# A change to a kernel

A Trainium2 kernel in raw Bass. Each change is traced through the code before it is run; then its result is given, and at the end why.

## The inputs

The reference program's inputs, by name, type and shape:

~~~text
L0_attn_x: float32 [8, 512, 128]
L0_attn_W1q: float32 [128, 128]
L0_attn_b1q: float32 [128]
L0_attn_W2q: float32 [128, 128]
L0_attn_b2q: float32 [128]
L0_attn_W1k: float32 [128, 128]
L0_attn_b1k: float32 [128]
L0_attn_W2k: float32 [128, 128]
L0_attn_b2k: float32 [128]
L0_attn_W1v: float32 [128, 128]
L0_attn_b1v: float32 [128]
L0_attn_W2v: float32 [128, 128]
L0_attn_b2v: float32 [128]
L0_attn_ln_w: float32 [128]
L0_attn_ln_b: float32 [128]
L0_ffn_w_gate: float32 [352, 128]
L0_ffn_w_up: float32 [352, 128]
L0_ffn_w_down: float32 [128, 352]
L1_attn_Wq: float32 [128, 1024]
L1_attn_bq: float32 [1024]
L1_attn_Wk: float32 [128, 64]
L1_attn_bk: float32 [64]
L1_attn_Wv: float32 [128, 64]
L1_attn_bv: float32 [64]
L1_attn_Wo: float32 [1024, 128]
L1_attn_bo: float32 [128]
L1_ffn_Wg: float32 [128, 8]
L1_ffn_bg: float32 [8]
L1_ffn_W1: float32 [8, 128, 512]
L1_ffn_b1: float32 [8, 512]
L1_ffn_W2: float32 [8, 512, 128]
L1_ffn_b2: float32 [8, 128]
~~~

## The kernel

This version passes the check below. Parts that the changes do not touch are left out, as marked.

~~~python
from contextlib import ExitStack
import numpy as np
import concourse.bass as bass
from concourse import mybir
F32 = mybir.dt.float32
F32R = mybir.dt.float32r
U32 = mybir.dt.uint32
ALU = mybir.AluOpType
ACT = mybir.ActivationFunctionType
X = mybir.AxisListType.X
P = 128
EPS = 1e-5
BLOCK = 16
FP4_MAX = 6.0
class Ring:
    def __init__(self, banks, order, base=None):
# ... lines 17 to 22 left out
    def at(self, name):
        bank, before = self.place[name]
        return bank, self.base(bank) + before
class Links:
    def __init__(self, engine, semaphore, base):
        self.engine, self.semaphore, self.base, self.count = engine, semaphore, base, 0
# ... lines 29 to 35 left out
def two_layers(nc, a, out):
    NB, S, D = a["L0_attn_x"].shape
    TT = S // P
    I0 = a["L0_ffn_w_gate"].shape[0]
    DK = a["L1_attn_Wk"].shape[1]
    H = a["L1_attn_Wq"].shape[1] // DK
    E = a["L1_ffn_Wg"].shape[1]
    HID = a["L1_ffn_W1"].shape[2]
    HC = HID // P
    IC = -(-I0 // P)
    IW = [min(P, I0 - P * c) for c in range(IC)]
    NBI, NBD = I0 // BLOCK, D // BLOCK
    SCALE0 = 1.0 / float(np.sqrt(np.float32(D * 256)))
    SCALE1 = 1.0 / float(np.sqrt(DK))
    assert (D, DK, TT, HC) == (P, 64, 4, 4) and H % 4 == 0
    ATT = H * TT
    STEPS = ATT + E * HC
    LAG = 3
    WIDE = 2
    PARTS = 4
    HEADS = 4
# ... lines 57 to 68 stand in the diff
        return ("o", *divmod(k, TT)) if k < ATT else ("ye", *divmod(k - ATT, HC))
    def step_of(kind, n, c):
        return (TT if kind == "o" else HC) * n + c + (0 if kind == "o" else ATT)
    ADD_AT = {step_of("ye", e, HC - 1) + LAG + 1: e for e in range(E)}
    assert max(ADD_AT) - STEPS < TURN_AT
    BEGIN_AT = {ATT + 2: "xt", ATT + 4: "k", ATT + 6: "v"}
    for h in range(LEAD):
        BEGIN_AT[ATT + 8 + 4 * h] = ("q", h)
    BEGIN_AT[ATT + 22] = ("mt", 0)
    def small_uses(k):
        (h, c), uses = divmod(k, TT), []
        ahead = h + LEAD
        if LEAD < ahead <= H and c == 0:
            uses.append(("mx", ahead - 1, TT - 1))
        if ahead < H:
            uses.append(("q", ahead) if c == 0 else ("mx", ahead, c - 1))
        if c == 1 and h % 2 == 1 and h < H - 1:
            uses.append(("mt", (h + 1) // 2))
        return uses + {1: ["gl"], 11: ["gt"]}.get(k, [])
    def begin_uses(k):
        uses = [BEGIN_AT[k]] if k in BEGIN_AT else []
# ... lines 90 to 96 stand in the diff
            7: [("s0", j) for j in range(TT)], 9: ["o0"], 13: ["xqt"], 15: [("g0", i) for i in range(TT)],
            17: [("u0", 0)], 19: [("u0", 1), ("ht", 0)], 21: [("dn", 0), ("u0", 2), ("ht", 1)],
            23: [("dn", 1), ("u0", 3), ("ht", 2)], 25: [("dn", 2), ("ht", 3)], 27: [("dn", 3)],
        }.get(s, [])
    def pe_order(first, last):
        order = []
        for k in range(STEPS):
# ... lines 104 to 109 stand in the diff
    SMALL = 4
    setup_uses = [("wt", n, c) for n in range(3) for c in range(IC)]
    before_uses = setup_uses + [u for s in range(L0_SLOTS) for u in l0_uses(s)] \
        + [u for k in range(STEPS) for u in begin_uses(k)]
    ring_before = Ring(SMALL, before_uses)
    first_row, per_row, last_row = (Ring(SMALL, pe_order(*which)).total
# ... lines 116 to 123 stand in the diff
    per_row_out = Ring(OUTB, wide_order).total
    scratch_g = nc.dram_tensor("gates_scratch", [E, S], F32, kind="Internal").ap()
    scratch_s = nc.dram_tensor("sums_scratch", [GROUP, S], F32, kind="Internal").ap()
    scratch_r = nc.dram_tensor("inverse_scratch", [GROUP, S], F32, kind="Internal").ap()
    ctx = ExitStack()
    with ctx:
        def sb(name, shape, dt=F32):
            return ctx.enter_context(nc.sbuf_tensor(name, shape, dt))
        def sem(name):
            return ctx.enter_context(nc.semaphore(name))
        w1_h, w1_l = sb("w1_h", [P, E, HID], F32R), sb("w1_l", [P, E, HID], F32R)
        w2_h, w2_l = sb("w2_h", [P, E * HC, P], F32R), sb("w2_l", [P, E * HC, P], F32R)
        wq_h, wq_l = sb("wq_h", [P, H, 2, DK], F32R), sb("wq_l", [P, H, 2, DK], F32R)
# ... lines 137 to 139 left out
        wo = sb("wo", [P, H // 2, P])
# ... lines 141 to 143 left out
        b0 = sb("b0", [P, 5])
        b2v_row, lnw_row, lnb_row = sb("b2v_row", [P, P]), sb("lnw_row", [P, P]), sb("lnb_row", [P, P])
        bq, bk = sb("bq", [P, H]), sb("bk", [P, 1])
        bv_row, bg_row = sb("bv_row", [P, DK]), sb("bg_row", [P, E])
        bo = sb("bo", [P, 1])
        b1, b2 = sb("b1", [P, E * HC]), sb("b2", [E, P])
        ident, causal = sb("ident", [P, P]), sb("causal", [P, P])
        earlier = sb("earlier", [P, E, E])
        ARENA = 7
        at = nc.sbuf_base + (-nc.sbuf_base) % 64
# ... lines 154 to 157 left out
        x0t, v0 = over("x0t", [P, S], 0), over("v0", [P, TT, P], 0)
        hid0, s0t, sg = over("hid0", [P, 3, S], 1), over("s0t", [P, TT, S], 1), over("sg", [P, TT, I0], 1)
        qk0, xq, xqt = over("qk0", [P, 2, S], 5), over("xq", [P, S], 5), over("xqt", [P, S], 6)
        hqt = over("hqt", [P, 2, IC, P], 4)
        q_hh, q_lm = sb("q_hh", [P, HEADS, S], F32R), sb("q_lm", [P, HEADS, S], F32R)
        xin, xn = sb("xin", [P, TT, P]), sb("xn", [P, TT, P])
# ... lines 164 to 176 left out
        on = sb("on", [P, H // 4, S])
        inv = sb("inv", [P, 2, S])
        gate_row = sb("gate_row", [P, 2, S])
        acc, yacc = sb("acc", [P, S]), sb("yacc", [P, S])
# ... lines 181 to 186 left out
        gate_t = sb("gate_t", [E, S])
        prod = sb("prod", [P, S])
        bank = [ctx.enter_context(nc.psum_tensor(f"bank{i}", [P, S], F32)) for i in range(8)]
        ps_small, ps_first, ps_out = bank[0:SMALL], bank[4:6], bank[6:8]
        w_small, w_big, x_loaded = sem("w_small"), [sem(f"w_big{i}") for i in range(RAW)], sem("x_loaded")
        w_fp4 = sem("w_fp4")
        consts, ones_set = sem("consts"), sem("ones_set")
        split_h, split_l = sem("split_h"), sem("split_l")
        small_full = [sem(f"small_full{i}") for i in range(SMALL)]
# ... lines 196 to 202 stand in the diff
        qh_done = sem("qh_done")
        m_loaded = [sem(f"m_loaded{i}") for i in range(2)]
        sums_stored, sums_loaded = sem("sums_stored"), sem("sums_loaded")
        inverted, inverse_stored = sem("inverted"), sem("inverse_stored")
        inv_loaded = [sem(f"inv_loaded{i}") for i in range(2)]
        normed = sem("normed")
        logits_ready, gate_exp = sem("logits_ready"), sem("gate_exp")
        gates_done, gates_stored = sem("gates_done"), sem("gates_stored")
        gate_loaded = [sem(f"gate_loaded{i}") for i in range(2)]
        y_ready, stored = sem("y_ready"), sem("stored")
        x1_done, x1_kept = sem("x1_done"), sem("x1_kept")
        x0_done, xq_done = sem("x0_done"), sem("xq_done")
        hq_done = sem("hq_done")
# ... lines 216 to 222 stand in the diff
        for e in range(E):
            pieces += [("w1", e), ("w2", e)]
        w1_dram, w2_dram = a["L1_ffn_W1"], a["L1_ffn_W2"]
        def piece_source(kind, n):
            if kind == "wq":
# ... lines 228 to 239 left out
        def piece_staged(kind, n):
            src = staged(n)
# ... lines 242 to 249 left out
        def read_out(eng, free, ring, name):
            i, before = ring.at(name)
            eng.wait_ge(free[i], before + 1)
# ... lines 253 to 268 left out
        def _(sp):
            def small(dst, src):
                sp.dma_start(dst, src).then_inc(w_small, 16)
            sp.dma_start(xin[:], a["L0_attn_x"][0].rearrange("(i p) d -> p i d", p=P)).then_inc(x_loaded, 16)
            sp.wait_ge(ones_set, 2)
            for stage, src in ((stage_gate, a["L0_ffn_w_gate"]), (stage_up, a["L0_ffn_w_up"])):
                full = P * (IC - 1)
                sp.dma_start(stage[:, 0:full].rearrange("p (c k) -> p c k", c=IC - 1),
                             src[0:full, :].rearrange("(c p) k -> p c k", p=P)).then_inc(w_fp4, 16)
                sp.dma_start(stage[0:IW[-1], full:], src[full:, :]).then_inc(w_fp4, 16)
# ... lines 279 to 296 left out
            for n, (kind, i) in enumerate(pieces):
                if n >= RAW:
                    sp.wait_ge(split_l, n - RAW + 1)
                dst = staged(n)
                if kind == "w2":
                    dst = dst.rearrange("p (c f) -> p c f", c=HC)
                sp.dma_start(dst, piece_source(kind, i)).then_inc(w_big[n % RAW], 16)
            class held:
                @staticmethod
                def wait_ge(semaphore, value):
                    value = value if isinstance(value, int) else sp.snap(sp.to_reg(value))
                    sp.wait_ge(ones_set, 2)
                    sp.wait_ge(semaphore, value)
# ... lines 310 to 318 left out
            def row(b, first, last):
                ring, ring_out = rings(b, first, last)
                def load_inverse(h):
                    held.wait_ge(normed, b * H + max(h - 1, 0))
# ... lines 323 to 329 left out
                for k in range(STEPS):
                    h, c = divmod(k, TT)
                    for use in small_uses(k) + ([] if last else begin_uses(k)):
                        if use[0] == "mt":
                            store_m(ring, use[1])
                        if use == "gt":
# ... lines 336 to 338 left out
                            sp.dma_start(scratch_g, gate_t[:]).then_inc(gates_stored, 16)
                    if k == TURN_AT and not first:
                        store_out(ring, b - 1)
                    if c == 0 and 2 <= h <= H + 1:
                        o = h - 2
                        if o % GROUP == 0:
                            held.wait_ge(sums_loaded, (b * (H // GROUP) + o // GROUP) * 16)
# ... lines 346 to 348 left out
                        if o % GROUP == GROUP - 1:
                            held.wait_ge(sums_stored, (b * H + o + 1) * 16)
                            held.wait_ge(inverted, b * (H // GROUP) + o // GROUP)
                            sp.dma_start(sums[:], scratch_s.rearrange("g (p n) -> (g p) n", p=P // GROUP))\
                              .then_inc(sums_loaded, 16)
                    if c == 1 and h >= 6 and h % GROUP == 2 and h // GROUP <= H // GROUP:
                        g = h // GROUP - 1
                        for i in range(2):
                            held.wait_ge(inv_loaded[i], (b * (H // 2) + g * (GROUP // 2)) * 16)
                        held.wait_ge(inverted, b * (H // GROUP) + g + 1)
                        sp.dma_start(scratch_r.rearrange("g (p n) -> (g p) n", p=P // GROUP), sums[:])\
                          .then_inc(inverse_stored, 16)
                        held.wait_ge(inverse_stored, (b * (H // GROUP) + g + 1) * 16)
# ... lines 362 to 373 left out
                    if k == TURN_AT and not last:
                        held.wait_ge(x1_kept, b + 1)
                        sp.dma_start(xin[:], a["L0_attn_x"][b + 1].rearrange("(i p) d -> p i d", p=P))\
                          .then_inc(x_loaded, 16)
# ... lines 378 to 381 left out
        def _(pool):
# ... lines 383 to 385 left out
            pool.memset(causal[:], 1.0).then_inc(ones_set, 1)
# ... lines 387 to 396 left out
            def row(b, first, last):
                for k in range(STEPS):
                    pool.wait_ge(wide_full, b * STEPS + k + 1)
# ... lines 400 to 403 left out
        def _(act):
            act.wait_ge(w_small, (N_SMALL + 1) * 16)
            def drain(ring, name, then):
                i, n = ring.at(name)
                act.wait_ge(small_full[i], n + 1)
                then(ps_small[i]).then_inc(small_free[i], 1)
            def l0(ring, s):
                if s == 2:
                    drain(ring, "x0t", lambda ps: act.activation(x0t[:], ps[:], ACT.Identity))
                if s == 4:
                    for j, name in enumerate(("hq", "hk", "hv")):
                        drain(ring, name, lambda ps: act.activation(hid0[:, j, :], ps[:], ACT.Gelu, bias=b0[:, j:j + 1]))
                if s == 10:
                    drain(ring, "o0", lambda ps: act.activation(v0[:], ps[:].rearrange("p (i d) -> p i d", i=TT),
                                                                ACT.Identity))
                if s == 14:
                    drain(ring, "xqt", lambda ps: act.activation(xqt[:], ps[:], ACT.Identity))
                if s == 16:
                    for i in range(TT):
                        drain(ring, ("g0", i), lambda ps: act.activation(sg[:, i, :], ps[:, 0:I0], ACT.Silu))
                if s in (20, 22, 24, 26):
                    i = (s - 20) // 2
                    if i >= 2:
                        slot, m = ring.at(("dn", i - 2))
                        act.wait_ge(small_full[slot], m + 1)
                    last = IW[-1]
                    def out_of(ps):
                        act.activation(hqt[:, i % 2, 0:IC - 1, :],
                                       ps[:, 0:(IC - 1) * P].rearrange("p (c t) -> p c t", c=IC - 1), ACT.Identity)
                        return act.activation(hqt[0:last, i % 2, IC - 1, :], ps[0:last, (IC - 1) * P:IC * P],
                                              ACT.Identity)
                    drain(ring, ("ht", i), out_of)
            def round_q(ring, n, h, used):
                i, m = ring.at(("q", h))
                act.wait_ge(small_full[i], m + 1)
# ... lines 439 to 441 left out
            def begin(ring, n, k):
                for use in begin_uses(k):
                    if use == "xt":
                        i, m = ring.at("xt")
                        act.wait_ge(small_full[i], m + 1)
                        act.wait_ge(x_copied, n)
                        act.activation(next_h[:], ps_small[i][:], ACT.Identity).then_inc(xh_done, 1)
                    if use == "k":
                        i, m = ring.at("k")
                        act.wait_ge(small_full[i], m + 1)
# ... lines 452 to 466 left out
            act.activation(wg_h[:], stage_g, ACT.Identity).then_inc(split_h, 1)
            for n in range(3):
                for c in range(IC):
                    i, k = ring_before.at(("wt", n, c))
                    act.wait_ge(small_full[i], k + 1)
# ... lines 472 to 476 left out
                    act.activation(w, ps, ACT.Identity).then_inc(small_free[i], 1)
# ... lines 478 to 485 left out
            def row(b, first, last):
                ring, ring_out = rings(b, first, last)
                for k in range(STEPS):
                    h, c = divmod(k, TT)
                    kind, n, m = job(k)
                    act.wait_ge(first_full, b * STEPS + k + 1)
                    act.wait_ge(second_done, steps_before(b, first, k - PARTS + 1))
                    act.wait_ge(lo_done, steps_before(b, first, k - WIDE + 1))
                    for dst in (part_h[:, k % PARTS, :], wide[:, k % WIDE, :]):
                        if kind == "o":
                            ins = act.activation(dst, ps_first[k % 2][:], ACT.Exp, scale=SCALE1)
                        else:
                            ins = act.activation(dst, ps_first[k % 2][:], ACT.Gelu_apprx_tanh,
                                                 bias=b1[:, HC * n + m:HC * n + m + 1])
                    ins.then_inc(wide_full, 1)
                    if not last:
                        l0(ring, l0_piece(k))
                    for use in small_uses(k):
                        if use[0] == "q":
                            o = use[1] - HEADS
                            round_q(ring, b, use[1], b * STEPS + (step_of("o", o, TT) if o >= 0 else 0))
# ... lines 507 to 510 left out
                        act.activation(gp[:], gp[:], ACT.Exp).then_inc(gate_exp, 1)
                    if c == TT - 1 and 1 <= h <= H:
                        o = h - 1
                        i, _ = ring_out.at(("o", o))
                        act.wait_ge(second_done, b * STEPS + step_of("o", o, TT))
# ... lines 516 to 530 stand in the diff
                peak, scale, inverse = qs[:, 0, 0:blocks], qs[:, 1, 0:blocks], qs[:, 2, 0:blocks]
                link(dve.tensor_reduce(peak, v(src), X, ALU.max, apply_absolute_value=True))
# ... lines 533 to 615 stand in the diff
                dve.scalar_tensor_tensor(q_lm[0:DK, h % HEADS, :], ps_small[i][0:DK, :], bq[0:DK, h:h + 1],
                                         q_hh[0:DK, h % HEADS, :].bitcast(F32), ALU.add, ALU.subtract)\
                   .then_inc(small_free[i], 1)
            def maximum(ring, h, j):
                i, m = ring.at(("mx", h, j))
                dve.wait_ge(small_full[i], m + 1)
                col = TT * (h % 2) + j
                dve.tensor_reduce(mneg[:, (h // 2) % 2, col:col + 1], ps_small[i][:], X, ALU.max, negate=True)\
                   .then_inc(small_free[i], 1)
            def copy_m(ring, n, g):
                i, m = ring.at(("mt", g))
                dve.wait_ge(small_full[i], m + 1)
                dve.wait_ge(m_loaded[g % 2], (n * (H // 4) + g // 2) * 16)
                dve.tensor_copy(mrow[:, g % 2, :], ps_small[i][0:2 * TT, 0:P]).then_inc(small_free[i], 1)
            def begin(ring, n, k, link):
                for use in begin_uses(k):
                    if use == "xt":
                        i, _ = ring.at("xt")
                        dve.wait_ge(xh_done, n + 1)
                        dve.tensor_tensor(next_l[:], ps_small[i][:], next_h[:].bitcast(F32), ALU.subtract)\
                           .then_inc(small_free[i], 1)
                    if use == "k":
                        i, _ = ring.at("k")
                        dve.wait_ge(k_rounded, 2 * n + 2)
                        dve.scalar_tensor_tensor(k_hl[DK:, :], ps_small[i][DK:, :], bk[DK:, 0:1],
                                                 k_hl[DK:, :].bitcast(F32), ALU.add, ALU.subtract)\
                           .then_inc(small_free[i], 1)
                    if use == "v":
                        i, m = ring.at("v")
                        dve.wait_ge(small_full[i], m + 1)
                        dve.tensor_tensor(vf, ps_small[i][:, 0:TT * DK].rearrange("p (i d) -> p i d", i=TT),
                                          bv_row[:].unsqueeze(1).to_broadcast([P, TT, DK]), ALU.add)\
                           .then_inc(small_free[i], 1)
                        dve.wait_ge(small_free[i], m + 1)
# ... lines 650 to 658 left out
            def split(n):
                dve.wait_ge(split_h, n + 2)
                for hi, lo in zip(*piece_parts(*pieces[n])):
                    last = dve.tensor_tensor(lo, piece_staged(pieces[n][0], n), hi.bitcast(F32), ALU.subtract)
                last.then_inc(split_l, 1)
            link = Links(dve, dve_set, 0)
# ... lines 665 to 671 stand in the diff
            dve.tensor_tensor(wv_l[:], stage_v, wv_h[:].bitcast(F32), ALU.subtract)
# ... lines 673 to 683 stand in the diff
                begin(ring_before, 0, k, link)
            read_out(dve, small_free, ring_before, "xt")
            assert link.count == N_BEGIN_LINKS
            def turned(ring, b):
                i, m = ring.at("yt")
                dve.wait_ge(small_full[i], m + 1)
                dve.wait_ge(x1_kept, b + 1)
                dve.tensor_tensor(prod[:].rearrange("p (i d) -> p i d", i=TT),
                                  ps_small[i][:].rearrange("p (i d) -> p i d", i=TT), x1[:], ALU.add)\
                   .then_inc(small_free[i], 1)
            def row(b, first, last):
                ring, ring_out = rings(b, first, last)
                link = Links(dve, dve_l1, b * N_L1_LINKS + N_BEGIN_LINKS)
                link0 = Links(dve, dve_l0, (b + 1) * N_L0_LINKS)
                dve.wait_ge(first_full, b * STEPS)
# ... lines 699 to 701 left out
                def logits():
                    i, n = ring.at("gl")
                    dve.wait_ge(small_full[i], n + 1)
                    dve.tensor_tensor(gp[:], ps_small[i][:, 0:TT * E].rearrange("p (i e) -> p i e", i=TT),
                                      bg_row[:].unsqueeze(1).to_broadcast([P, TT, E]), ALU.add)\
                       .then_inc(small_free[i], 1)
                    dve.wait_ge(small_free[i], n + 1)
                    link(dve.tensor_reduce(gs[:, 0, :], gp[:], X, ALU.max))
                    dve.tensor_tensor(gp[:], gp[:], over_e(gs[:, 0, :]), ALU.subtract).then_inc(logits_ready, 1)
                def gates():
                    dve.wait_ge(gate_exp, b + 1)
# ... lines 713 to 724 stand in the diff
                    link(dve.tensor_tensor(gcmp, gcmp, geq, ALU.add))
                    chosen = gsel[:].rearrange("p i e -> p (i e)")
# ... lines 727 to 732 stand in the diff
                    dve.tensor_tensor(gsel[:], gsel[:], over_e(gs[:, 3, :]), ALU.mult).then_inc(gates_done, 1)
                def copy_gates():
                    i, n = ring.at("gt")
                    dve.wait_ge(small_full[i], n + 1)
                    dve.wait_ge(gates_stored, b * 16)
                    dve.tensor_copy(gate_t[:], ps_small[i][0:E, :]).then_inc(small_free[i], 1)
                def add_expert(link, ring_out, b, e):
                    i, n = ring_out.at(("ye", e))
                    dve.wait_ge(second_done, b * STEPS + step_of("ye", e, HC - 1) + 1)
                    dve.wait_ge(gate_loaded[e % 2], (b * (E // 2) + e // 2 + 1) * 16)
                    if e == 0:
                        dve.tensor_tensor(acc[:], ps_out[i][:], gate_row[:, 0, :], ALU.mult)\
                           .then_inc(out_free[i], 1)
                    else:
                        if e == 1:
                            dve.wait_ge(stored, b * 16)
                        dve.tensor_tensor(prod[:], ps_out[i][:], gate_row[:, e % 2, :], ALU.mult)\
                           .then_inc(out_free[i], 1)
                        dve.wait_ge(out_free[i], n + 1)
                        link(dve.tensor_tensor(acc[:], acc[:], prod[:], ALU.add))
# ... lines 753 to 762 stand in the diff
                        elif use[0] == "mx":
                            maximum(ring, use[1], use[2])
                        elif use[0] == "mt":
                            copy_m(ring, b, use[1])
                        elif use == "gl":
                            logits()
                        elif use == "gt":
                            copy_gates()
                    if k + STEPS in ADD_AT and not first:
                        finish(b - 1)
                    if k in ADD_AT:
                        add_expert(link, ring_out, b, ADD_AT[k])
                    if k == TURN_AT:
                        if not first:
                            turned(ring, b - 1)
                            i, m = ring.at("yt")
                            dve.wait_ge(small_free[i], m + 1)
# ... lines 780 to 787 stand in the diff
                        dve.reciprocal(sums[:], sums[:]).then_inc(inverted, 1)
# ... lines 789 to 809 stand in the diff
            rows_of(dve, row)
        @block.tensor
        def _(pe):
            def into(ring, name, fill):
                i, n = ring.at(name)
                pe.wait_ge(small_free[i], n)
                fill(ps_small[i]).then_inc(small_full[i], 1)
# ... lines 817 to 824 left out
            def l0(ring, n, s):
                if s == 1:
                    pe.wait_ge(x0_done, n + 1)
# ... lines 828 to 858 left out
                if s == 13:
                    pe.wait_ge(xq_done, n + 1)
# ... lines 861 to 866 left out
                if s in (21, 23, 25, 27):
                    i = (s - 21) // 2
                    read_out(pe, small_free, ring, ("ht", i))
                    def down(ps):
                        for c in range(IC):
                            last = pe.matmul(ps[:, 0:P], hqt[0:IW[c], i % 2, c, :], wd0[0:IW[c], c, :],
                                             start=(c == 0), stop=(c == IC - 1))
                        return last
# ... lines 875 to 879 left out
                if s in (19, 21, 23, 25):
                    i = (s - 19) // 2
                    pe.wait_ge(hq_done, n * TT + i + 1)
# ... lines 883 to 891 left out
            def scores_for_maximum(ring, n, h, j):
                pe.wait_ge(qh_done, n * H + h + 1)
# ... lines 894 to 898 left out
            def by_token(x_hi, x_lo, w_h, w_l, n):
                def fill(ps):
                    for i in range(TT):
                        t = slice(P * i, P * i + P)
                        last = three(ps[:, n * i:n * i + n], x_hi[:, t], x_lo[:, t], w_h[:], w_l[:])
                    return last
                return fill
            def begin(ring, n, k):
                for use in begin_uses(k):
                    if use == "xt":
                        pe.wait_ge(x1_done, n + 1)
# ... lines 910 to 926 left out
            def second(b, k):
                kind, h, c = job(k)
                i, n = out_ring(b).at((kind, h))
                if c == 0:
                    pe.wait_ge(out_free[i], n)
                pe.wait_ge(lo_done, b * STEPS + k + 1)
                w_h, w_l = (v_h[:, c, :], v_l[:, c, :]) if kind == "o" else (w2_h[:, HC * h + c, :],
                                                                             w2_l[:, HC * h + c, :])
                three(ps_out[i][:], w_h, w_l, part_h[:, k % PARTS, :], part_l[:, k % PARTS, :],
                      start=(c == 0), stop=(c == TT - 1)).then_inc(second_done, 1)
            def turn_output(ring, b):
                pe.wait_ge(y_ready, b + 1)
                into(ring, "yt", lambda ps: turn(ps, lambda i: acc[:, P * i:P * i + P]))
            def row(b, is_first, is_last):
                ring, ring_out = rings(b, is_first, is_last)
                def first(k):
                    pe.wait_ge(wide_full, steps_before(b, is_first, k - 1))
                    ps = ps_first[k % 2][:]
                    kind, h, c = job(k)
                    if kind == "o":
                        if c == 0:
                            if h >= LEAD:
                                read_out(pe, small_free, ring, ("q", h))
                            pe.wait_ge(m_loaded[(h // 2) % 2], (b * (H // 4) + h // 4 + 1) * 16)
                        t = slice(P * c, P * c + P)
                        pe.matmul(ps, k_hl[:, t], q_hh[:, h % HEADS, :], start=True, stop=False)
                        last = pe.matmul(ps, k_h1[0:DK + 1, t], q_lm[0:DK + 1, h % HEADS, :], start=False, stop=True)
                    else:
                        w = slice(P * c, P * c + P)
# ... lines 956 to 970 stand in the diff
                        last = pe.transpose(ps[0:E, P * i:P * i + P], gsel[:, i, :], ident[:])
# ... lines 972 to 977 stand in the diff
                                pe.wait_ge(x_copied, b + 1)
                            query(ring, use[1], x_h, x_l)
                        elif use[0] == "mx":
                            scores_for_maximum(ring, b, use[1], use[2])
                        elif use[0] == "mt":
                            turn_maxima(ring, use[1])
                        elif use == "gl":
                            into(ring, "gl", by_token(x_h, x_l, wg_h, wg_l, E))
                        else:
                            into(ring, "gt", turn_gates)
                    if k == TURN_AT and not is_first:
                        turn_output(ring, b - 1)
                    if k in WO_AT:
# ... lines 991 to 998 stand in the diff
                if not is_last:
                    begun(ring, b + 1)
                else:
                    for k in range(STEPS - LAG, STEPS):
                        second(b, k)
            pe.wait_ge(consts, 1)
            for n, (stage, _) in enumerate(fp4_stages):
                pe.wait_ge(wq_done, n + 1)
                for c in range(IC):
                    if n < 2:
                        into(ring_before, ("wt", n, c),
                             lambda ps: pe.transpose(ps[:, 0:IW[c]], stage[0:IW[c], P * c:P * c + P],
                                                     ident[0:IW[c], 0:IW[c]]))
                    else:
                        into(ring_before, ("wt", n, c),
                             lambda ps: pe.transpose(ps[0:IW[c], 0:P], stage[:, P * c:P * c + IW[c]], ident[:]))
# ... lines 1015 to 1046 left out
~~~

## The check

Each version is built for the chip and then run in the instruction-level simulator with its race detector on. The run must end, and the outputs must be finite and agree with the reference within bounds. A version can fail by a data race, a semaphore race, a deadlock, NaN or inf, wrong values, a read of memory that it has not written, or a refusal by the build. The simulator fills memory that was never written with NaN and refuses most reads of bytes that still belong to an earlier tile.

## Change 1, to the kernel above

~~~diff
--- before.py
+++ after.py
@@ -57,12 +57,16 @@
     LEAD = 3
     RAW = 6
     GROUP = 4
-    WO_AT = [ATT - 3 * TT, ATT + 20]
+    WO_AT = [ATT - 3 * TT + 2, ATT + 22]
     NORM_AT = [TT * (GROUP * (o // GROUP) + 7 + (o % GROUP) // 2) + 1 + 2 * (o % 2) for o in range(H)]
-    L0_AT = [9]
-    for s in range(1, 28, 2):
-        L0_AT += [L0_AT[-1] + 3, L0_AT[-1] + 4]
-    L0_SLOTS = len(L0_AT)
+    L0_AT = {1: 13, 2: 14, 3: 16, 4: 17, 5: 19, 7: 22, 9: 25, 10: 26, 13: 28, 14: 29, 15: 31, 16: 32}
+    for s in range(17, 29, 2):
+        L0_AT[s] = 34 + 2 * (s - 17)
+        L0_AT[s + 1] = L0_AT[s] + 1
+    L0_SLOTS = 29
+    L0_DVE = [9, 10, 11, 12, 14, 15, 17, 18, 20, 23, 24, 27, 28, 29, 30, 31, 32] \
+        + [k for i in range(TT) for k in (35 + 4 * i, 36 + 4 * i, 37 + 4 * i)] + [51, 55, 56, 57, 58]
+    GATE_STEPS = [5, 6, 7, 8]
     TURN_AT = 5
     GATES_AT = 20
     def job(k):
@@ -90,7 +94,7 @@
         h, j = divmod(k - ATT - 10, TT)
         return uses + ([("mx", h, j)] if 0 <= h < LEAD else [])
     def l0_piece(k):
-        return L0_AT.index(k) if k in L0_AT else None
+        return next((s for s, at in L0_AT.items() if at == k), None)
     def l0_uses(s):
         return {
             1: ["x0t"], 3: ["hq", "hk", "hv"], 5: ["qt", "kt", "v0"],
@@ -104,6 +108,8 @@
             order += small_uses(k)
             if k == TURN_AT and not first:
                 order.append("yt")
+            if k in WO_AT:
+                order.append(("wo", WO_AT.index(k)))
             if not last:
                 order += l0_uses(l0_piece(k)) + begin_uses(k)
         return order
@@ -116,8 +122,6 @@
                                     for which in ((True, False), (False, False), (False, True)))
     wide_order = []
     for k in range(STEPS + LAG):
-        if k in WO_AT:
-            wide_order.append(("wo", WO_AT.index(k)))
         if k >= LAG and job(k - LAG)[2] == 0:
             wide_order.append(job(k - LAG)[:2])
     OUTB = 2
@@ -196,7 +200,6 @@
         small_free = [sem(f"small_free{i}") for i in range(SMALL)]
         first_full, wide_full = sem("first_full"), sem("wide_full")
         lo_done, second_done = sem("lo_done"), sem("second_done")
-        wo_done = sem("wo_done")
         out_free = [sem(f"out_free{i}") for i in range(OUTB)]
         v_done = sem("v_done")
         k_rounded, xh_done, x_copied = sem("k_rounded"), sem("xh_done"), sem("x_copied")
@@ -216,7 +219,7 @@
         wt_done, wq_done = sem("wt_done"), sem("wq_done")
         dve_l1, dve_l0, dve_set, dve_last = sem("dve_l1"), sem("dve_l0"), sem("dve_set"), sem("dve_last")
         N_SMALL = 24
-        N_BEGIN_LINKS, N_L1_LINKS, N_L0_LINKS = 1, 19, 100
+        N_BEGIN_LINKS, N_L1_LINKS, N_L0_LINKS = 1, 19, 91
         pieces = []
         for n in range(2):
             pieces.append(("wq", n))
@@ -516,15 +519,12 @@
                         act.wait_ge(normed, b * H + max(o - RAW + 1, 0))
                         act.activation(raw[:, o % RAW, :], ps_out[i][:], ACT.Identity)\
                            .then_inc(out_free[i], 1)
-                    if k == WO_AT[0] + 2:
-                        i, _ = ring_out.at(("wo", 0))
-                        act.wait_ge(wo_done, 2 * b + 1)
-                        act.activation(yacc[:], ps_out[i][:], ACT.Identity, bias=bo[:, 0:1])\
-                           .then_inc(out_free[i], 1)
+                    if k == WO_AT[0]:
+                        drain(ring, ("wo", 0), lambda ps: act.activation(yacc[:], ps[:], ACT.Identity, bias=bo[:, 0:1]))
             rows_of(act, row)
         @block.vector
         def _(dve):
-            def fp4(link, src, dst, blocks, last):
+            def fp4(link, src, dst, blocks, last, tags=(None, None, None)):
                 n = blocks * BLOCK
                 v = lambda t: t.rearrange("p (b k) -> p b k", k=BLOCK)
                 wide_ = lambda t: t.unsqueeze(2).to_broadcast([P, blocks, BLOCK])
@@ -533,83 +533,108 @@
                 link(dve.tensor_scalar(scale, peak, 1.0 / FP4_MAX, 1e-12, ALU.mult, ALU.max))
                 link(dve.reciprocal(inverse, scale))
                 link(dve.tensor_scalar(inverse, inverse, 1.0 - 2.0 ** -22, None, ALU.mult))
+                if tags[0] is not None:
+                    yield tags[0]
                 link(dve.tensor_tensor(v(t1[:, 0:n]), v(src), wide_(inverse), ALU.mult))
                 link(dve.tensor_scalar(t2[:, 0:n].bitcast(U32), t1[:, 0:n].bitcast(U32), 0x7F800000, None,
                                        ALU.bitwise_and))
+                if tags[1] is not None:
+                    yield tags[1]
                 link(dve.tensor_scalar(t2[:, 0:n], t2[:, 0:n], 1.0, 1.5 * 2.0 ** 22, ALU.max, ALU.mult))
                 link(dve.tensor_tensor(t1[:, 0:n], t1[:, 0:n], t2[:, 0:n], ALU.add))
                 link(dve.tensor_tensor(t1[:, 0:n], t1[:, 0:n], t2[:, 0:n], ALU.subtract))
+                if tags[2] is not None:
+                    yield tags[2]
                 last(dve.tensor_tensor(v(dst), v(t1[:, 0:n]), wide_(scale), ALU.mult))
-            def norm(link, dst, src, last):
+            def norm(link, dst, src, last, tag):
                 for i in range(TT):
                     ins = dve.bn_stats(stats[:, i, :], src[:, i, :])
                 link(ins, lambda: dve.wait_ge(consts, 5))
                 for i in range(TT):
                     ins = dve.bn_aggr(mv[:, i, :], stats[:, i, :])
                 link(ins)
+                yield tag
                 var, root, half = rs[:, 0, :], rs[:, 1, :], rs[:, 2, :]
                 link(dve.tensor_scalar(var, mv[:, :, 1], EPS, None, ALU.add))
                 link(dve.tensor_scalar(root.bitcast(U32), var.bitcast(U32), 1, None, ALU.logical_shift_right))
                 link(dve.tensor_scalar(root.bitcast(U32), root.bitcast(U32), -1.0, float(0x5F3759DF), ALU.mult,
                                        ALU.add))
-                for _ in range(4):
+                for n in range(3):
                     link(dve.scalar_tensor_tensor(half, root, -0.5, root, ALU.mult, ALU.mult))
                     link(dve.tensor_tensor(half, half, var, ALU.mult))
                     link(dve.scalar_tensor_tensor(root, half, 1.5, root, ALU.add, ALU.mult))
+                    if n == 0:
+                        yield tag
+                yield tag
                 for i in range(TT):
                     ins = dve.tensor_scalar(dst[:, i, :], src[:, i, :], mv[:, i, 0:1], rs[:, 1, i:i + 1],
                                             ALU.subtract, ALU.mult)
                 last(ins)
-            def l0(ring, n, s, link):
+            def l0(ring, n, link):
                 def full(name):
                     i, m = ring.at(name)
                     dve.wait_ge(small_full[i], m + 1)
                     return ps_small[i], small_free[i], m + 1
                 def wide_(t):
                     return t[:].unsqueeze(1).to_broadcast([P, TT, P])
-                if s == 0:
-                    dve.wait_ge(x_loaded, (n + 1) * 16)
-                    norm(link, xn, xin, lambda ins: ins.then_inc(x0_done, 1))
-                if s == 6:
-                    for j, name in enumerate(("qt", "kt")):
-                        ps, free, _ = full(name)
-                        dve.tensor_scalar(qk0[:, j, :], ps[:], b0[:, 3 + j:4 + j], None, ALU.add).then_inc(free, 1)
-                    ps, free, _ = full("v0")
-                    dve.tensor_tensor(v0[:], ps[:].rearrange("p (i d) -> p i d", i=TT), wide_(b2v_row), ALU.add)\
-                       .then_inc(free, 1)
-                if s == 8:
-                    for j in range(TT):
-                        ps, free, _ = full(("s0", j))
-                        last = dve.scalar_tensor_tensor(s0t[:, j, P * j:P * j + P], ps[:, P * j:P * j + P],
-                                                        SCALE0, causal[:], ALU.mult, ALU.mult)
-                        if j < TT - 1:
-                            last = dve.tensor_scalar(s0t[:, j, P * (j + 1):], ps[:, P * (j + 1):],
-                                                     SCALE0, None, ALU.mult)
-                        last.then_inc(free, 1)
-                if s == 11:
-                    read_out(dve, small_free, ring, "o0")
-                    norm(link, v0, v0, link)
-                    link(dve.tensor_tensor(v0[:], v0[:], wide_(lnw_row), ALU.mult))
-                    link(dve.tensor_tensor(v0[:], v0[:], wide_(lnb_row), ALU.add))
-                    link(dve.tensor_tensor(xin[:], xin[:], v0[:], ALU.add))
-                if s == 12:
-                    fp4(link, xn[:].rearrange("p i d -> p (i d)"), xq[:], TT * NBD,
-                        lambda ins: ins.then_inc(xq_done, 1))
-                if s in (22, 24, 26, 28):
-                    i = (s - 22) // 2
+                yield 0
+                dve.wait_ge(x_loaded, (n + 1) * 16)
+                yield from norm(link, xn, xin, lambda ins: ins.then_inc(x0_done, 1), 0)
+                yield 2
+                dve.wait_ge(x0_done, n + 1)
+                quantise = fp4(link, xn[:].rearrange("p i d -> p (i d)"), xq[:], TT * NBD,
+                               lambda ins: ins.then_inc(xq_done, 1), (2, 4, 8))
+                yield next(quantise)
+                yield next(quantise)
+                last_product = next(quantise)
+                yield 6
+                for j, name in enumerate(("qt", "kt")):
+                    ps, free, _ = full(name)
+                    dve.tensor_scalar(qk0[:, j, :], ps[:], b0[:, 3 + j:4 + j], None, ALU.add).then_inc(free, 1)
+                ps, free, _ = full("v0")
+                dve.tensor_tensor(v0[:], ps[:].rearrange("p (i d) -> p i d", i=TT), wide_(b2v_row), ALU.add)\
+                   .then_inc(free, 1)
+                yield 8
+                for j in range(TT):
+                    ps, free, _ = full(("s0", j))
+                    last = dve.scalar_tensor_tensor(s0t[:, j, P * j:P * j + P], ps[:, P * j:P * j + P],
+                                                    SCALE0, causal[:], ALU.mult, ALU.mult)
+                    if j < TT - 1:
+                        last = dve.tensor_scalar(s0t[:, j, P * (j + 1):], ps[:, P * (j + 1):],
+                                                 SCALE0, None, ALU.mult)
+                    last.then_inc(free, 1)
+                yield last_product
+                for _ in quantise:
+                    pass
+                yield 11
+                read_out(dve, small_free, ring, "o0")
+                yield from norm(link, v0, v0, link, 11)
+                yield 11
+                link(dve.tensor_tensor(v0[:], v0[:], wide_(lnw_row), ALU.mult))
+                link(dve.tensor_tensor(v0[:], v0[:], wide_(lnb_row), ALU.add))
+                yield 11
+                link(dve.tensor_tensor(xin[:], xin[:], v0[:], ALU.add))
+                def down(i):
                     ps, free, m = full(("dn", i))
                     dve.tensor_tensor(xin[:, i, :], xin[:, i, :], ps[:, 0:P], ALU.add).then_inc(free, 1)
-                if s in (18, 20, 22, 24):
-                    i = (s - 18) // 2
+                for i in range(TT):
+                    s = 18 + 2 * i
+                    yield s
                     if i == 0:
                         read_out(dve, small_free, ring, ("g0", TT - 1))
+                    if i >= 2:
+                        down(i - 2)
                     ps, free, m = full(("u0", i))
                     dve.tensor_tensor(sg[:, i, :], sg[:, i, :], ps[:, 0:I0], ALU.mult).then_inc(free, 1)
                     dve.wait_ge(free, m)
-                    fp4(link, sg[:, i, :], sg[:, i, :], NBI, lambda ins: ins.then_inc(hq_done, 1))
-                if s == 28:
-                    read_out(dve, small_free, ring, ("dn", TT - 1))
-                    norm(link, xn, xin, lambda ins: ins.then_inc(x1_done, 1))
+                    yield from fp4(link, sg[:, i, :], sg[:, i, :], NBI, lambda ins: ins.then_inc(hq_done, 1),
+                                   (s, s, None))
+                yield 26
+                down(TT - 2)
+                yield 28
+                down(TT - 1)
+                read_out(dve, small_free, ring, ("dn", TT - 1))
+                yield from norm(link, xn, xin, lambda ins: ins.then_inc(x1_done, 1), 28)
             def lo_q(ring, n, h):
                 i, m = ring.at(("q", h))
                 dve.wait_ge(qh_done, n * H + h + 1)
@@ -665,7 +690,8 @@
             link(dve.memset(k_h1[DK:DK + 1, :].bitcast(F32), 1.0))
             dve.wait_ge(w_fp4, 5 * 16)
             for stage, blocks in fp4_stages:
-                fp4(link, stage, stage, blocks, lambda ins: (ins.then_inc(wq_done, 1)))
+                for _ in fp4(link, stage, stage, blocks, lambda ins: ins.then_inc(wq_done, 1)):
+                    pass
             dve.wait_ge(split_h, 1)
             for hi, lo in zip(copies(wk_h), copies(wk_l)):
                 dve.tensor_tensor(lo, stage_k, hi.bitcast(F32), ALU.subtract)
@@ -673,11 +699,13 @@
             link(dve.tensor_tensor(wg_l[:], stage_g, wg_h[:].bitcast(F32), ALU.subtract))
             dve.wait_ge(consts, 5)
             link = Links(dve, dve_l0, 0)
+            cuts = l0(ring_before, 0, link)
+            tag = next(cuts)
             for s in range(max(L0_SLOTS, len(pieces))):
                 if s < len(pieces):
                     split(s)
-                if s < L0_SLOTS:
-                    l0(ring_before, 0, s, link)
+                while tag == s:
+                    tag = next(cuts, None)
             assert link.count == N_L0_LINKS, link.count
             link = Links(dve, dve_l1, 0)
             for k in range(STEPS):
@@ -713,12 +741,14 @@
                     link(dve.tensor_reduce(gs[:, 1, :], gp[:], X, ALU.add))
                     link(dve.reciprocal(gs[:, 2, :], gs[:, 1, :]))
                     link(dve.tensor_tensor(gp[:], gp[:], over_e(gs[:, 2, :]), ALU.mult))
+                    yield
                     for i in range(TT):
                         this = gp[:, i, :].unsqueeze(2).to_broadcast([P, E, E])
                         other = gp[:, i, :].unsqueeze(1).to_broadcast([P, E, E])
                         dve.tensor_tensor(gcmp[:, E * i:E * i + E, :], other, this, ALU.is_gt)
                         last = dve.tensor_tensor(geq[:, E * i:E * i + E, :], other, this, ALU.is_equal)
                     link(last)
+                    yield
                     flat = geq.rearrange("p (i j) o -> p i (j o)", i=TT)
                     link(dve.tensor_tensor(flat, flat, earlier[:].rearrange("p j o -> p (j o)").unsqueeze(1)
                                            .to_broadcast([P, TT, E * E]), ALU.mult))
@@ -727,6 +757,7 @@
                     link(dve.tensor_reduce(chosen, gcmp, X, ALU.add))
                     link(dve.scalar_tensor_tensor(chosen, chosen, 1.5, gp[:].rearrange("p i e -> p (i e)"),
                                                   ALU.is_lt, ALU.mult))
+                    yield
                     link(dve.tensor_reduce(gs[:, 3, :], gsel[:], X, ALU.add))
                     link(dve.tensor_scalar(gs[:, 3, :], gs[:, 3, :], 1e-8, None, ALU.add))
                     link(dve.reciprocal(gs[:, 3, :], gs[:, 3, :]))
@@ -753,10 +784,15 @@
                 def finish(b):
                     add_expert(Links(dve, dve_last, b), out_ring(b), b, E - 1)
                     dve.tensor_tensor(acc[:], acc[:], yacc[:], ALU.add).then_inc(y_ready, 1)
+                cuts, gate_cuts = l0(ring, b + 1, link0), gates()
+                if not last:
+                    next(cuts)
                 for k in range(STEPS):
                     h, c = divmod(k, TT)
-                    if not last:
-                        l0(ring, b + 1, l0_piece(k), link0)
+                    if k in L0_DVE and not last:
+                        next(cuts, None)
+                    if k in GATE_STEPS:
+                        next(gate_cuts, None)
                     for use in small_uses(k):
                         if use[0] == "q":
                             lo_q(ring, b, use[1])
@@ -780,8 +816,6 @@
                         dve.tensor_copy(x1[:], xin[:]).then_inc(x1_kept, 1)
                     if not last:
                         begin(ring, b + 1, k, link)
-                    if k == 6:
-                        gates()
                     if c == 0 and h >= 6 and h % GROUP == 2 and h // GROUP <= H // GROUP:
                         g = h // GROUP - 1
                         dve.wait_ge(sums_loaded, (b * (H // GROUP) + g + 1) * 16)
@@ -789,21 +823,20 @@
                     if k in NORM_AT:
                         o = NORM_AT.index(k)
                         dve.wait_ge(inv_loaded[o % 2], (b * (H // 2) + o // 2 + 1) * 16)
-                        if o == 0:
-                            dve.wait_ge(wo_done, 2 * b)
                         if o == H // 2:
-                            dve.wait_ge(wo_done, 2 * b + 1)
+                            i, n = ring.at(("wo", 0))
+                            dve.wait_ge(small_full[i], n + 1)
                         dve.tensor_tensor(on[DK * (o % 2):DK * (o % 2) + DK, (o // 2) % (H // 4), :],
                                           raw[0:DK, o % RAW, :], inv[0:DK, o % 2, :], ALU.mult).then_inc(normed, 1)
-                    if k == WO_AT[1] + 1:
-                        i, n = ring_out.at(("wo", 1))
-                        dve.wait_ge(wo_done, 2 * b + 2)
-                        read_out(dve, out_free, ring_out, ("wo", 0))
-                        dve.tensor_tensor(yacc[:], yacc[:], ps_out[i][:], ALU.add).then_inc(out_free[i], 1)
+                    if k == WO_AT[1]:
+                        i, n = ring.at(("wo", 1))
+                        dve.wait_ge(small_full[i], n + 1)
+                        read_out(dve, small_free, ring, ("wo", 0))
+                        dve.tensor_tensor(yacc[:], yacc[:], ps_small[i][:], ALU.add).then_inc(small_free[i], 1)
                 if not last:
                     read_out(dve, small_free, ring, "xt")
                     assert link.count == N_L1_LINKS, link.count
-                    assert link0.count == N_L0_LINKS, link0.count
+                    assert link0.count == N_L0_LINKS and next(cuts, None) is None, link0.count
                 else:
                     finish(b)
                     turned(ring_end, b)
@@ -956,15 +989,15 @@
                         last = three(ps, w1_h[:, h, w], w1_l[:, h, w], x_h[:], x_l[:])
                     last.then_inc(first_full, 1)
                 def project(half):
-                    i, n = ring_out.at(("wo", half))
-                    pe.wait_ge(out_free[i], n)
                     pe.wait_ge(normed, b * H + (half + 1) * (H // 2))
-                    for g in range(H // 4):
-                        last = pe.matmul(ps_out[i][:], wo[:, half * (H // 4) + g, :], on[:, g, :], start=(g == 0),
-                                         stop=(half == 0 and g == H // 4 - 1))
-                    if half:
-                        last = pe.matmul(ps_out[i][:], b2[:], gate_t[:], start=False, stop=True)
-                    last.then_inc(wo_done, 1)
+                    def fill(ps):
+                        for g in range(H // 4):
+                            last = pe.matmul(ps[:], wo[:, half * (H // 4) + g, :], on[:, g, :], start=(g == 0),
+                                             stop=(half == 0 and g == H // 4 - 1))
+                        if half:
+                            last = pe.matmul(ps[:], b2[:], gate_t[:], start=False, stop=True)
+                        return last
+                    into(ring, ("wo", half), fill)
                 def turn_gates(ps):
                     pe.wait_ge(gates_done, b + 1)
                     for i in range(TT):
@@ -972,6 +1005,8 @@
                     return last
                 for k in range(STEPS):
                     first(k)
+                    if k < LAG and not is_first:
+                        second(b - 1, STEPS + k - LAG)
                     for use in small_uses(k):
                         if use[0] == "q":
                             if use[1] == LEAD:
@@ -991,8 +1026,6 @@
                         project(WO_AT.index(k))
                     if k >= LAG:
                         second(b, k - LAG)
-                    elif not is_first:
-                        second(b - 1, STEPS + k - LAG)
                     if not is_last:
                         l0(ring, b + 1, l0_piece(k))
                         begin(ring, b + 1, k)
~~~

### Trace

1. Hunks in order.
- Constants: `WO_AT` shifts by 2; `L0_AT` becomes a dict from slot to step; new `L0_DVE` and `GATE_STEPS`.
- `l0_piece`: reverse lookup in the dict.
- `pe_order`: ("wo", half) enters the small ring; `wide_order` loses it.
- `wo_done` is removed; `N_L0_LINKS` goes from 100 to 91.
- ACT: `yacc` is drained from the small ring at `WO_AT[0]`.
- DVE `fp4`, `norm`, `l0`: become generators with tagged yields; three Newton rounds instead of four; quantisation of `xn` moves ahead of the qt/kt/v0 work.
- Set-up: drives the generator by tag. Row: one `next(cuts, None)` for each k in `L0_DVE`; the gates are also cut.
- DVE norm and wo: wait on `small_full` instead of `wo_done`.
- PE: `project` goes through `into`; the previous row's `second` moves before the small uses.

2. Sizes. `project(0)` waits for `normed` = H/2 and `project(1)` for H. With H = 16, ATT = 64. `NORM_AT` for o = 7 is 4·(4+7+1)+1+2 = 51, and for o = 15 it is 4·(12+7+1)+3 = 83. `WO_AT` is [54, 86], formerly [52, 84]. With H = 8 the old value 20 would precede o = 3 at step 35, so H = 16 fits the passing code.

3. Does the link count reach 91? `norm` links 2 + 3 + 9 = 14; three calls give 42, plus 1 because `v0` passes `link` as `last`. `fp4` links 9; five calls give 45. The lnw, lnb and xin links add 3. 42 + 1 + 45 + 3 = 91, so the assertion holds. The old count was 51 + 1 + 45 + 3 = 100, which agrees.

4. Do three Newton rounds suffice? The seed is off by about 3.4 %, then about 1.8e-3, 5e-6 and about 4e-11, below fp32 rounding. Values are not at risk here.

5. Do the yields of `l0` match `L0_DVE`? Yields in order: #1 is `yield 0`; #2 to #4 come from the first `norm`; #5 is `yield 2`; #6 and #7 are the two `yield next(quantise)`. The third, `last_product = next(quantise)`, does not yield. #8 is `yield 6`, #9 `yield 8`, #10 `yield last_product`, #11 `yield 11`, #12 to #14 are `norm`, #15 and #16 are `yield 11`. Each of the four i gives three, #17 to #28. #29 is 26, #30 is 28, #31 to #33 are `norm`. There are 33 yields, so 33 segments after the priming `next(cuts)`.
`L0_DVE` has 17 + 12 + 5 = 34 entries. There is one entry more than there are segments.

6. Where does the spare entry fall? Segment j follows yield #j and runs at `L0_DVE[j-1]`. Segments 1 to 4 run at 9, 10, 11, 12 (norm). Segments 5, 6, 7 run at 14, 15, 17 (quantise). Segment 8, the qt/kt/v0 work, runs at 18. Segment 9, the s0 work, runs at 20. Segment 17, the first u0, runs at 32; segment 30, `down(TT - 1)`, at 51. The 34th entry, 58, gets None, so the closing assertion would not notice.

7. PE fills these at `L0_AT`: s = 5 at step 19, s = 7 at 22, s = 17 at 34, s = 27 at 54. Thus DVE at its step 18 executes `full("qt")`, `full("kt")`, `full("v0")`, filled by PE at step 19, and it does so before its own `small_uses(18)`. Is that merely a late wait, or a cycle? DVE instructions wait in queue order, so `maximum` of step 18 stands behind the wait; the Trainium skill's PSUM page gives the VectorE queue as strict FIFO.

8. Small ring around there. `small_uses(17)` has h = 4, c = 1, giving mx(7,0); step 18 gives mx(7,1); step 19 gives mx(7,2), then `l0_uses(5)`: qt, kt, v0. The order is mx70, mx71, mx72, qt, kt, v0. `into` waits for `small_free[i]` before it fills. If the 4 slots are dealt in turn, v0 takes the slot of mx71, four uses earlier. mx71 is freed only by `maximum` at DVE step 18, which stands behind `full("v0")`. PE waits for DVE and DVE waits for PE. The body of `Ring` is left out, so dealing in turn is not printed.

9. Does a cycle exist whatever the dealing? Suppose step 18 passes. At DVE step 20 segment 9 waits for `("s0", 0)`, which PE fills at step 22, after `small_uses` of 20, 21 and 22. Those are mx(7,3) and q8 (h = 5, c = 0), mx(8,0), mx(8,1). That is four small tiles. Each is freed only by DVE: mx by `maximum`, q by the `scalar_tensor_tensor` of `lo_q`, which increments `small_free`. All of these come after the cut in DVE steps 20, 21 and 22. `SMALL` is 4, so with none of them freed PE cannot fill all of these and s0 as well. DVE cannot pass `full(("s0", 0))`. The cycle closes under any assignment to four slots.

10. Does something let DVE get past it? `next(cuts, None)` stands before the `for use in small_uses(k)` loop, so the cut is issued first. The segment has no way to skip. The hang needs a row that is not last; `first_row, per_row, last_row` with (True, False) shows a first row followed by another.

11. Set-up: the tags 0, 0, 0, 0, 2, 2, 4, 6, 8, 8, 11, … do not decrease, and `while tag == s` runs each in its slot. Segment 8 has tag 6, after PE's s = 5. Set-up therefore has the intended alignment and does not stop earlier.

12. Other places, briefly. `into(ring, ("wo", half), fill)` stands in `pe_order` after yt and before the l0 uses, matching PE's order of small uses, `project`, l0. The DVE wait for `("wo", 0)` at o = 8 (step 61) follows `project(0)` at 54, so `on` is not overwritten early. `yacc` is written by ACT at 54, after `finish(b - 1)` has read it; `read_out` of ("wo", 0) orders DVE's add at 86. `gates` has four segments for `GATE_STEPS` 5 to 8, done before "gt" at step 11.

13. Weighing: the one fault found is the misaligned `L0_DVE`. It is certain in the first row, at DVE step 18 with slots dealt in turn, and at step 20 at the latest by the slot count. The forecast is a hang in which PE waits on `small_free` and DVE on `small_full`.

Verdict before the run: it deadlocks (chance of passing: 4 in 100).

### Result

The version deadlocked.

~~~text
DeadlockException: Deadlock detected!
simulate(): machine quiescent with 45 timeline(s) still parked — deadlock:
  core 0 I-1141: parked on SemWait { wait: SyncWait { sync_type: semaphore, id: 122, ant_name: Some("wide_full"), wait_mode: sem_ge_imm, wait_value: Some(21), wait_reg: None }, receive_overhead_ns: 35 }
  core 0 I-169: parked on SemWait { wait: SyncWait { sync_type: semaphore, id: 119, ant_name: Some("small_free2"), wait_mode: sem_ge_imm, wait_value: Some(24), wait_reg: None }, receive_overhead_ns: 0 }
  core 0 I-2129: parked on SemWait { wait: SyncWait { sync_type: semaphore, id: 121, ant_name: Some("first_full"), wait_mode: sem_ge_imm, wait_value: Some(21), wait_reg: None }, receive_overhead_ns: 4 }
[cut]
~~~

## Trying a fix

Steps 5 to 9 of the trace found this fault. The parked waits first_full 21 and wide_full 21 put PE inside step 19, short of first(20); small_free2 24 is an `into` wait. The spare 18 in L0_DVE must go. The printed message is cut.

~~~diff
--- before.py
+++ after.py
@@ -65,5 +65,5 @@
         L0_AT[s + 1] = L0_AT[s] + 1
     L0_SLOTS = 29
-    L0_DVE = [9, 10, 11, 12, 14, 15, 17, 18, 20, 23, 24, 27, 28, 29, 30, 31, 32] \
+    L0_DVE = [9, 10, 11, 12, 14, 15, 17, 20, 23, 24, 27, 28, 29, 30, 31, 32] \
         + [k for i in range(TT) for k in (35 + 4 * i, 36 + 4 * i, 37 + 4 * i)] + [51, 55, 56, 57, 58]
     GATE_STEPS = [5, 6, 7, 8]
~~~

With 33 entries for 33 segments, qt/kt/v0 run at 20 after PE's 19, s0 at 23 after 22, o0 at 27 after ACT's 26, the first u0 at 35 after 34, and the last down at 55 after 54. The link total stays 91 and the generator ends at 58. What could still fail is a fault hidden by the hang: scratch `t1` and `scale` stay live from 17 to 24, and their placement is left out. Set-up uses the same order, so that weighs little. Chance of passing: 88 in 100.

The patched version passed the check.

The run confirms that dropping the 18 ends the hang and that no later fault in the simulator was hidden by it; the patched version was not run on a chip. The patch cures the fault and gives up no part of the change. One phrase in the cause goes too far: "small_free2 24 is an `into` wait". `read_out` waits on `small_free` as well, and the line names no engine.

## Why change 1 failed

The deciding rule is in the code: a queue's wait must not precede its own release of the bank that the awaited producer needs. The PSUM page's strict FIFO for VectorE supports it. Before the change, PE and DVE both took their slots from one `L0_AT` through `l0_piece`, so slot 6 could not run ahead of slot 5. The semaphore cycle would hang a chip too; no chip run is shown.

The trace in hindsight. The forecast was right, by the right cause. Steps 5 to 8 decided it, and the patched version passes with the one entry removed.

Step 9 is false in "That is four small tiles": step 21 has h = 5, c = 1, so `small_uses` adds ("mt", 3), freed by `copy_m` on DVE. The count is five, and the cycle there closes all the more.

Step 8 rested on the left-out `Ring`. The failing run fits dealing in turn, since PE stopped in step 19, so step 9's fallback was never reached. Step 2 assumes H = 16; its argument rules out H = 8 and does not fix 16, but the fault does not depend on it.

To carry over. When work is cut into generator segments driven by a list of steps, count yields against list entries, and check that each segment's waits are met by steps the producer can reach before this queue frees its next bank. A closing `next(cuts, None) is None` does not catch a list with an extra entry.
